# A change to a kernel

A Trainium2 kernel in raw Bass. Each change is traced through the code before it is run; then its result is given, and at the end why.

## The inputs

From the reference program:

~~~python
kernel_name = 'mk_adj_resnorm_d2_adj_r2_2effc1'
_drawn_inputs = setup_inputs
def setup_inputs(seed: int=0):
    np.random.seed(seed)
    _w = jnp.asarray
    def _rec_inputs():
        import jax
        import jax.numpy as jnp
        _gk = jax.random.key(seed)
        x = -0.000929 + 1 * jax.random.normal(jax.random.fold_in(_gk, 1), (8192, 64), jnp.float32)
        _w = (1.0 + jnp.arange(8192, dtype=jnp.float32)) ** (-0.5)
        _w = _w / _w.mean()
        _pij = jnp.clip(0.00195312 * _w[:, None] * _w[None, :], 0.0, 1.0)
        _a = jax.random.uniform(jax.random.fold_in(_gk, 2), (8192, 8192)) < _pij
        _a = jnp.logical_or(_a, jnp.eye(8192, dtype=bool))
        _af = _a.astype(jnp.float32)
        _af = _af * jax.random.uniform(jax.random.fold_in(_gk, 3), (8192, 8192), jnp.float32, 0.05, 1)
        adj = _af
        return (x, adj)
    x, adj = _rec_inputs()
    def _L0_gnn_setup():
        import jax, jax.numpy as jnp
        import numpy as np
        P_DROP = 0.1
        key = jax.random.key(seed)
        k1, k2, k3 = jax.random.split(key, 3)
        N, D = (8192, 64)
        x = jax.random.normal(k1, (N, D), dtype=jnp.float32)
        adj = jax.random.uniform(k2, (N, N), dtype=jnp.float32)
        u = jax.random.uniform(k3, (N, D), dtype=jnp.float32)
        return {'x': x, 'adj': adj, 'u': u}
    _L0_gnn_all = _L0_gnn_setup()
    _L0_gnn_in = {k: v for k, v in _L0_gnn_all.items() if k in ('u',)}
    del _L0_gnn_all
    def _L1_gnn_setup():
        import jax, jax.numpy as jnp
        import numpy as np
        N, D_IN, D_OUT = (8192, 64, 64)
        AVG_DEG = 32.0
        L2_EPS = 1e-12
        key = jax.random.key(seed)
        kx, ka, kw, kb = jax.random.split(key, 4)
        X = jax.random.normal(kx, (N, D_IN), dtype=jnp.float32)
        adj = (jax.random.uniform(ka, (N, N)) < AVG_DEG / N).astype(jnp.float32)
        bound = 1.0 / np.sqrt(2 * D_IN)
        W = jax.random.uniform(kw, (2 * D_IN, D_OUT), dtype=jnp.float32, minval=-bound, maxval=bound)
        b = jax.random.uniform(kb, (D_OUT,), dtype=jnp.float32, minval=-bound, maxval=bound)
        return {'X': X, 'adj': adj, 'W': W, 'b': b}
    _L1_gnn_all = _L1_gnn_setup()
    _L1_gnn_in = {k: v for k, v in _L1_gnn_all.items() if k in ('W', 'b')}
    del _L1_gnn_all
    return {'x': x, 'adj': adj, 'L0_gnn_u': _L0_gnn_in['u'], 'L1_gnn_W': _L1_gnn_in['W'], 'L1_gnn_b': _L1_gnn_in['b']}
def setup_inputs(seed=0):
    import zlib
    import numpy as np
    out = dict(_drawn_inputs(seed))
    spreads = {}
    factors = {'L1_gnn_b': 3.594}
    for name, (base, spread) in spreads.items():
        noise = np.random.default_rng([zlib.crc32(name.encode()), seed]).standard_normal(out[name].shape)
        drawn = base * np.exp(spread * noise) if base else spread * noise
        out[name] = jnp.asarray(drawn.astype(out[name].dtype))
    for name, factor in factors.items():
        out[name] = (out[name] * factor).astype(out[name].dtype)
    return out
~~~

## The kernel

This version passes the check below.

~~~python
from collections import namedtuple
from contextlib import ExitStack
import concourse.bass as bass
from concourse import mybir
N, D, P = 8192, 64, 128
BLK = 512
TPB = BLK // P
NB = N // BLK
P_DROP = 0.1
LN_EPS = 1e-5
L2_EPS = 1e-12
SLOTS = 18
KEPT = 12
DEFER = 13
AHEAD = 8
EARLY = 4
RUN = 2
CHUNKS = 4
STAGE = 4
SHORT = 1
XU_AFTER = (2, 4, 6)
UP_HALVES = {"U": (0, 1, 0, 1), "L": (0, 0, 0, 0), "CU": (1, 1, 1, 1), "C": ()}
Use = namedtuple("Use", "i j slot loads")
def keep_in_sbuf():
    def stay(i, j):
        return range(i, j + 1 if j < DEFER else NB)
    kept, live = set(), [0] * NB
    for i, j in sorted(((i, j) for i in range(NB) for j in range(i, NB)), key=lambda b: (len(stay(*b)), b)):
        if all(live[s] < KEPT for s in stay(i, j)):
            kept.add((i, j))
            for s in stay(i, j):
                live[s] += 1
    return kept
def spread(*lists):
    at = [((n - n % RUN + 0.5) / len(ls), m, x) for m, ls in enumerate(lists) for n, x in enumerate(ls)]
    return [x for _, _, x in sorted(at, key=lambda e: e[:2])]
def step_events(k):
    if k == 0:
        return [("U", j) for j in range(NB)]
    kept = keep_in_sbuf()
    wide = [("U", j) for j in range(k, NB) if (k, j) not in kept]
    band = [("U", j) for j in range(k, NB) if (k, j) in kept]
    low = [("L", j) for j in range(k - 1)]
    pairs = [("C", m, k - 1) for m in range((k + 1) // 2)][::-1] if k - 1 < DEFER else []
    if pairs and k % 2:
        pairs[0] = ("CU",) + pairs[0][1:] + ((band or wide).pop()[1],)
    free = spread(wide, low)
    head, rest = free[:AHEAD], free[AHEAD:]
    hot = [p for p in pairs if all(b in kept or b[0] == k for b in blocks_of(k, p))]
    cold = [p for p in pairs if p not in hot]
    return head + hot[:1] + spread(rest, cold, hot[1:]) + spread(band, [("L", k - 1)])
def closing_order():
    return [NB // 2 - 2, NB // 2 - 1] + list(range(NB // 2 - 3, -1, -1))
def blocks_of(k, ev):
    if ev[0] in "UL":
        return [(k, ev[1])]
    rows = [i for i in (2 * ev[1], 2 * ev[1] + 1) if i <= ev[2]]
    return [(i, ev[2]) for i in rows] + ([(k, ev[3])] if ev[0] == "CU" else [])
def closing_groups(m):
    return [[(i, j) for i in (2 * m, 2 * m + 1) if i <= j] for j in range(max(DEFER, 2 * m), NB)]
def plan():
    kept = keep_in_sbuf()
    groups = [blocks_of(k, ev) for k in range(NB) for ev in step_events(k)]
    groups += [g for m in closing_order() for g in closing_groups(m)]
    order = [b for g in groups for b in g]
    last = {b: n for n, b in enumerate(order)}
    free_at, sums_at, loads_in = [0] * SLOTS, [0] * SLOTS, [0] * SLOTS
    held, uses, loads, sums, met = {}, [], [], 0, set()
    for group in groups:
        begin = len(uses)
        for b in group:
            if b not in held:
                slot = min((s for s in range(SLOTS) if free_at[s] is not None and free_at[s] <= begin),
                           key=lambda s: (free_at[s], s))
                loads.append((b[0], b[1], slot, free_at[slot], sums_at[slot]))
                loads_in[slot] += 1
                free_at[slot] = None
                sums_at[slot] = 0
                held[b] = slot
            slot = held[b]
            if b not in met:
                met.add(b)
                sums += 1
                sums_at[slot] = sums
            uses.append(Use(b[0], b[1], slot, loads_in[slot]))
        for n, b in enumerate(group):
            if begin + n == last[b] or b not in kept:
                free_at[held.pop(b)] = begin + n + 1
    return uses, loads
def graph_layers_kernel(nc: bass.Bass, x: bass.AP, adj: bass.AP, u: bass.AP, w: bass.AP, b: bass.AP, out: bass.AP):
    fp32 = mybir.dt.float32
    ALU = mybir.AluOpType
    ACT = mybir.ActivationFunctionType
    AX = mybir.AxisListType
    PAIRS = NB // 2
    PT = 2 * TPB
    CT = N // P // CHUNKS
    uses, loads = plan()
    events = [step_events(k) for k in range(NB)]
    order = closing_order()
    step_end, group_end, n = [], [], 0
    for k in range(NB):
        for ev in events[k]:
            n += len(blocks_of(k, ev))
            if ev[0] in ("C", "CU"):
                group_end.append(n)
            if ev[0] != "C":
                end = n
        step_end.append(end)
    for m in order:
        n += sum(len(g) for g in closing_groups(m))
        group_end.append(n)
    with ExitStack() as ctx:
        def sb(name, shape):
            return ctx.enter_context(nc.sbuf_tensor(name, shape, fp32))
        def sem(name):
            return ctx.enter_context(nc.semaphore(name))
        adj_slots = sb("adj_slots", [P, SLOTS, TPB, BLK])
        feats = sb("feats", [P, N // P, 2 * D])
        agg2 = sb("agg2", [P, PAIRS, BLK])
        sums = sb("sums", [P, TPB, BLK])
        sums_folded = sb("sums_folded", [P, BLK])
        agg1 = sb("agg1", [P, BLK])
        stat = sb("stat", [P, 8, PT])
        rdeg = sb("rdeg", [P, N // P])
        ident = sb("ident", [P, P])
        ident_two = sb("ident_two", [P, D])
        ones = sb("ones", [P, 1])
        w_par = sb("w_par", [P, 2, 2 * D])
        bias = sb("bias", [P, D])
        psum = ctx.enter_context(nc.psum_tensor("psum", [P, 8, BLK], fp32))
        UP = [psum[:, 0, :], psum[:, 2, :]]
        LOW = [psum[D:2 * D, 1, :], psum[D:2 * D, 3, :]]
        COL = [psum[:, 4, :], psum[:, 5, :]]
        NAT = psum[:, 6, :]
        X1T = psum[:, 7, :]
        operands = [sums[:, 0:2, :], sums[:, 2:4, :]]
        work, squares = (sums_folded[:, n * TPB * D:(n + 1) * TPB * D].rearrange("p (t d) -> p t d", d=D)
                         for n in range(2))
        rows_work, rows_squares = (feats[:, n * PT:(n + 1) * PT, 0:D] for n in range(2))
        results = [agg2[:, m, :].rearrange("p (t d) -> p t d", d=D) for m in range(PAIRS)]
        x_stage = adj_slots[:, SLOTS - STAGE:SLOTS - STAGE // 2].rearrange("p s t n -> p (s t n)")
        u_stage = adj_slots[:, SLOTS - STAGE // 2:].rearrange("p s t n -> p (s t n)")
        slot_loaded = [sem(f"slot_loaded{s}") for s in range(SLOTS)]
        xu_loaded = [sem(f"xu_loaded{c}") for c in range(CHUNKS)]
        const_loaded = sem("const_loaded")
        masked = sem("masked")
        xd_ready = sem("xd_ready")
        consts_made = sem("consts_made")
        block_used = sem("block_used")
        summed = sem("summed")
        folded = sem("folded")
        up_out = sem("up_out")
        low_out = sem("low_out")
        nat_done = sem("nat_done")
        nat_read = sem("nat_read")
        ln_var = sem("ln_var")
        ln_std = sem("ln_std")
        x1_ready = sem("x1_ready")
        col_out = sem("col_out")
        x1t_done = sem("x1t_done")
        x1t_out = sem("x1t_out")
        z_done = sem("z_done")
        z_read = sem("z_read")
        agg_ready = sem("agg_ready")
        sq_ready = sem("sq_ready")
        norm_ready = sem("norm_ready")
        centred = sem("centred")
        squared = sem("squared")
        result_ready = sem("result_ready")
        stored = sem("stored")
        made = sem("made")
        dve_did = sem("dve_did")
        block = ctx.enter_context(nc.Block())
        @block.sync
        def _(sp):
            def load_xu(c):
                part = slice(c * CT * D, (c + 1) * CT * D)
                sp.dma_start(x_stage[:, part], x[:, part]).then_inc(xu_loaded[c], 16)
                sp.dma_start(u_stage[:, part], u[:, part]).then_inc(xu_loaded[c], 16)
            load_xu(0)
            staged = True
            for n, (i, j, slot, used, added) in enumerate(loads):
                if staged and slot >= SLOTS - STAGE:
                    sp.wait_ge(xd_ready, 2 * CHUNKS)
                    staged = False
                if used:
                    sp.wait_ge(block_used, used)
                if added:
                    sp.wait_ge(summed, added)
                sp.dma_start(adj_slots[:, slot], adj[i, j]).then_inc(slot_loaded[slot], 16)
                if n in XU_AFTER:
                    load_xu(1 + XU_AFTER.index(n))
                if n == 8:
                    for par in range(2):
                        own, agg = (1 - par) * D, par * D
                        sp.wait_ge(consts_made, 1)
                        sp.dma_start(w_par[agg:agg + D, par, 0:D], w[D:2 * D, :]).then_inc(const_loaded, 16)
                        sp.dma_start(w_par[own:own + D, par, 0:D], w[D:2 * D, :]).then_inc(const_loaded, 16)
                        sp.dma_start(w_par[own:own + D, par, D:2 * D], w[0:D, :]).then_inc(const_loaded, 16)
                    sp.dma_start(bias[:, :], b.partition_broadcast(P)).then_inc(const_loaded, 16)
        @block.gpsimd
        def _(pool):
            nc.gpsimd.memset(ident[:, :], 0.0).then_inc(made, 1)
            nc.gpsimd.memset(w_par[:, :, :], 0.0).then_inc(made, 1)
            nc.gpsimd.memset(ones[:, :], 1.0).then_inc(made, 1)
            nc.gpsimd.memset(agg2[0:D, 0, :], 0.0).then_inc(made, 1)
            pool.wait_ge(made, 4)
            nc.gpsimd.affine_select(out=ident[:, :], in_=ident[:, :], compare_op=ALU.not_equal, fill=1.0,
                                    base=0, pattern=[[-1, P]], channel_multiplier=1).then_inc(made, 1)
            pool.wait_ge(made, 5)
            nc.gpsimd.tensor_tensor(ident_two[:, :], ident[:, 0:D], ident[:, D:2 * D],
                                    ALU.add).then_inc(consts_made, 1)
        @block.scalar
        def _(act):
            for c in range(CHUNKS):
                tiles = slice(c * CT, (c + 1) * CT)
                part = slice(c * CT * D, (c + 1) * CT * D)
                act.wait_ge(masked, c + 1)
                nc.scalar.activation(feats[:, tiles, 0:D], u_stage[:, part].rearrange("p (t d) -> p t d", d=D),
                                     ACT.Copy, scale=1.0 / (1.0 - P_DROP)).then_inc(xd_ready, 1)
                nc.scalar.copy(feats[:, tiles, D:2 * D],
                               x_stage[:, part].rearrange("p (t d) -> p t d", d=D)).then_inc(xd_ready, 1)
            for k in range(NB):
                act.wait_ge(block_used, step_end[k])
                if k >= 1:
                    act.wait_ge(nat_done, k)
                nc.scalar.copy(agg1[:, :], UP[k % 2]).then_inc(up_out, 1)
                if k >= 1:
                    half = (k % 2) * D
                    nc.scalar.copy(agg2[half:half + D, k // 2, :], LOW[k % 2]).then_inc(low_out, 1)
                act.wait_ge(ln_var, k + 1)
                nc.scalar.activation(stat[:, 3, 0:TPB], stat[:, 2, 0:TPB], ACT.Sqrt).then_inc(ln_std, 1)
            def finish(q):
                act.wait_ge(sq_ready, 2 * q + 1)
                nc.scalar.activation(stat[:, 1, :], stat[:, 0, :], ACT.Sqrt).then_inc(norm_ready, 1)
                act.wait_ge(centred, q + 1)
                nc.scalar.activation(rows_squares, rows_work, ACT.Square).then_inc(squared, 1)
                act.wait_ge(sq_ready, 2 * q + 2)
                nc.scalar.activation(stat[:, 5, :], stat[:, 4, :], ACT.Sqrt).then_inc(norm_ready, 1)
                act.wait_ge(result_ready, q + 1)
                act.dma_start(out[:, order[q] * PT * D:(order[q] + 1) * PT * D],
                              agg2[:, order[q], :]).then_inc(stored, 16)
            for q, m in enumerate(order):
                act.wait_ge(x1t_done, q + 1)
                act.wait_ge(folded, NB)
                if q >= 2:
                    act.wait_ge(z_done, q - 1)
                nc.scalar.copy(operands[q % 2][D:2 * D, 0, :], X1T[D:2 * D, :]).then_inc(x1t_out, 1)
                nc.scalar.copy(operands[q % 2][0:D, 1, :], X1T[0:D, :]).then_inc(x1t_out, 1)
                if q >= 1:
                    finish(q - 1)
            finish(PAIRS - 1)
            act.wait_ge(stored, 16 * PAIRS)
        @block.vector
        def _(dve):
            did = [0]
            def then(ins):
                did[0] += 1
                ins.then_inc(dve_did, 1)
                dve.wait_ge(dve_did, did[0])
            def wide(a, t):
                return a.unsqueeze(2).to_broadcast([P, t, D])
            def mask(c):
                part = slice(c * CT * D, (c + 1) * CT * D)
                dve.wait_ge(xu_loaded[c], 32)
                nc.vector.scalar_tensor_tensor(out=u_stage[:, part], in0=u_stage[:, part], scalar=P_DROP,
                                               in1=x_stage[:, part], op0=ALU.is_ge,
                                               op1=ALU.mult).then_inc(masked, 1)
            use = iter(uses)
            added = [0]
            grouped = [0]
            opening = []
            def add_rows(v):
                dve.wait_ge(slot_loaded[v.slot], 16 * v.loads)
                if len(opening) < 2:
                    opening.append(v)
                if opening == [v]:
                    return
                blk = adj_slots[:, v.slot]
                if added[0]:
                    dve.wait_ge(summed, added[0])
                if opening[-1] == v:
                    if v.i >= 1:
                        dve.wait_ge(folded, v.i)
                    nc.vector.tensor_tensor(sums[:, :, :], adj_slots[:, opening[0].slot], blk,
                                            ALU.add).then_inc(summed, 2)
                    added[0] += 2
                else:
                    nc.vector.tensor_tensor(sums[:, :, :], sums[:, :, :], blk, ALU.add).then_inc(summed, 1)
                    added[0] += 1
            def fold_rows(k):
                opening.clear()
                dve.wait_ge(summed, added[0])
                then(nc.vector.tensor_tensor(sums[:, 0:2, :], sums[:, 0:2, :], sums[:, 2:4, :], ALU.add))
                if k >= 1:
                    dve.wait_ge(nat_done, k)
                    dve.wait_ge(x1_ready, k)
                nc.vector.tensor_tensor(sums_folded[:, :], sums[:, 0, :], sums[:, 1, :],
                                        ALU.add).then_inc(folded, 1)
            def centre_and_square(h, sq, total, t):
                then(nc.vector.tensor_reduce(total, h, AX.X, ALU.add))
                then(nc.vector.scalar_tensor_tensor(out=h, in0=wide(total, t), scalar=-1.0 / D, in1=h,
                                                    op0=ALU.mult, op1=ALU.add))
                then(nc.vector.tensor_tensor(sq, h, h, ALU.mult))
                then(nc.vector.tensor_reduce(total, sq, AX.X, ALU.add))
            def norm_rows(k):
                tiles = slice(k * TPB, (k + 1) * TPB)
                h = work
                agg = NAT[:, 0:TPB * D].rearrange("p (t d) -> p t d", d=D)
                dve.wait_ge(nat_done, k + 1)
                dve.wait_ge(xd_ready, 2 * CHUNKS)
                if k >= 1:
                    dve.wait_ge(x1_ready, k)
                then(nc.vector.tensor_tensor(h, agg, feats[:, tiles, D:2 * D], ALU.add))
                then(nc.vector.tensor_scalar(rdeg[:, tiles], NAT[:, TPB * D:TPB * D + TPB], 1.0, 1.0,
                                             ALU.add, ALU.max))
                nc.vector.reciprocal(rdeg[:, tiles], rdeg[:, tiles]).then_inc(nat_read, 1)
                centre_and_square(h, squares, stat[:, 0, 0:TPB], TPB)
                nc.vector.tensor_scalar(stat[:, 2, 0:TPB], stat[:, 0, 0:TPB], 1.0 / D, LN_EPS, ALU.mult,
                                        ALU.add).then_inc(ln_var, 1)
                dve.wait_ge(ln_std, k + 1)
                then(nc.vector.reciprocal(stat[:, 5, 0:TPB], stat[:, 3, 0:TPB]))
                nc.vector.tensor_tensor(feats[:, tiles, D:2 * D], h, wide(stat[:, 5, 0:TPB], TPB),
                                        ALU.mult).then_inc(x1_ready, 1)
            def add_column(m, j):
                g = grouped[0]
                top = 2 * D if 2 * m + 1 <= j else D
                row = min(j, 2 * m + 1)
                dve.wait_ge(block_used, group_end[g])
                if row >= 1:
                    dve.wait_ge(low_out, row)
                else:
                    dve.wait_ge(consts_made, 1)
                if g:
                    dve.wait_ge(col_out, g)
                nc.vector.tensor_tensor(agg2[0:top, m, :], COL[g % 2][0:top, :], agg2[0:top, m, :],
                                        ALU.add).then_inc(col_out, 1)
                grouped[0] += 1
            mask(0)
            for k in range(NB):
                for e, ev in enumerate(events[k]):
                    if e == EARLY and k >= 1:
                        norm_rows(k - 1)
                    if ev[0] in ("C", "CU"):
                        vs = [next(use) for _ in range(len(blocks_of(k, ev)))]
                        add_column(ev[1], ev[2])
                        if ev[0] == "CU":
                            add_rows(vs[-1])
                    else:
                        add_rows(next(use))
                    if k == 0 and e in XU_AFTER:
                        mask(1 + XU_AFTER.index(e))
                fold_rows(k)
            norm_rows(NB - 1)
            def normalise(q):
                m = order[q]
                tiles = slice(m * PT, (m + 1) * PT)
                z = psum[:, 2 * (q % 2):2 * (q % 2) + 2, :].rearrange("p r (c w) -> p (r c) w", w=2 * D)
                own = feats[:, tiles, D:2 * D]
                dve.wait_ge(z_done, q + 1)
                if q >= 1:
                    dve.wait_ge(result_ready, q)
                then(nc.vector.tensor_tensor(rows_work, z[:, :, 0:D], wide(rdeg[:, tiles], PT), ALU.mult))
                nc.vector.tensor_tensor(rows_work, z[:, :, D:2 * D], rows_work, ALU.add).then_inc(z_read, 1)
                dve.wait_ge(z_read, q + 1)
                then(nc.vector.tensor_tensor(rows_work, rows_work,
                                             bias[:, :].unsqueeze(1).to_broadcast([P, PT, D]), ALU.add))
                then(nc.vector.scalar_tensor_tensor(out=rows_squares, in0=rows_work, scalar=0.0,
                                                    in1=rows_work, op0=ALU.max, op1=ALU.mult))
                then(nc.vector.tensor_reduce(stat[:, 0, :], rows_squares, AX.X, ALU.add))
                nc.vector.tensor_scalar(stat[:, 0, :], stat[:, 0, :], L2_EPS * L2_EPS, None,
                                        ALU.max).then_inc(sq_ready, 1)
                dve.wait_ge(norm_ready, 2 * q + 1)
                then(nc.vector.reciprocal(stat[:, 2, :], stat[:, 1, :]))
                then(nc.vector.scalar_tensor_tensor(out=rows_work, in0=rows_work, scalar=0.0,
                                                    in1=wide(stat[:, 2, :], PT), op0=ALU.max, op1=ALU.mult))
                then(nc.vector.tensor_tensor(rows_work, rows_work, own, ALU.add))
                then(nc.vector.tensor_reduce(stat[:, 3, :], rows_work, AX.X, ALU.add))
                nc.vector.scalar_tensor_tensor(out=rows_work, in0=wide(stat[:, 3, :], PT), scalar=-1.0 / D,
                                               in1=rows_work, op0=ALU.mult, op1=ALU.add).then_inc(centred, 1)
            def finish(q):
                dve.wait_ge(squared, q + 1)
                then(nc.vector.tensor_reduce(stat[:, 3, :], rows_squares, AX.X, ALU.add))
                nc.vector.tensor_scalar(stat[:, 4, :], stat[:, 3, :], 1.0 / D, LN_EPS, ALU.mult,
                                        ALU.add).then_inc(sq_ready, 1)
                dve.wait_ge(norm_ready, 2 * q + 2)
                then(nc.vector.reciprocal(stat[:, 6, :], stat[:, 5, :]))
                nc.vector.tensor_tensor(results[order[q]], rows_work, wide(stat[:, 6, :], PT),
                                        ALU.mult).then_inc(result_ready, 1)
            grouped_in_steps = grouped[0]
            dve.wait_ge(x1_ready, NB)
            dve.wait_ge(block_used, step_end[-1])
            dve.wait_ge(const_loaded, 7 * 16)
            def close_columns(q):
                g, m = grouped[0], order[q]
                dve.wait_ge(block_used, group_end[g])
                dve.wait_ge(col_out, grouped_in_steps)
                dve.wait_ge(low_out, NB - 1)
                if q >= 2:
                    dve.wait_ge(z_done, q - 1)
                nc.vector.tensor_tensor(operands[q % 2][0:D, 0, :], COL[g % 2][0:D, :], agg2[0:D, m, :],
                                        ALU.add).then_inc(agg_ready, 1)
                nc.vector.tensor_tensor(operands[q % 2][D:2 * D, 1, :], COL[g % 2][D:2 * D, :],
                                        agg2[D:2 * D, m, :], ALU.add).then_inc(agg_ready, 1)
                grouped[0] += 1
            for q in range(PAIRS):
                if q == SHORT:
                    close_columns(q)
                    normalise(q - 1)
                elif q >= 1:
                    normalise(q - 1)
                    close_columns(q)
                else:
                    close_columns(q)
                if q >= 1:
                    finish(q - 1)
            normalise(PAIRS - 1)
            finish(PAIRS - 1)
        @block.tensor
        def _(pe):
            use = iter(uses)
            grouped = [0]
            known = [0]
            def x1_known(j):
                if j >= known[0]:
                    known[0] = j + 1
                    pe.wait_ge(x1_ready, j + 1)
            def arrived(v):
                pe.wait_ge(slot_loaded[v.slot], 16 * v.loads)
                return adj_slots[:, v.slot]
            def up(k, v, halves, seen, todo):
                blk = arrived(v)
                if v.i == 0 and v.j % (NB // CHUNKS) == 0:
                    pe.wait_ge(xd_ready, 2 * (v.j // (NB // CHUNKS)) + 2)
                for t, h in enumerate(halves):
                    todo[h] -= 1
                    yield nc.tensor.matmul(UP[k % 2][h * D:(h + 1) * D, :], feats[:, v.j * TPB + t, 0:D],
                                           blk[:, t, :], start=not seen[h], stop=not todo[h])
                    seen[h] = True
            def column(bank, v, seen, last):
                blk = arrived(v)
                h = v.i % 2
                for t in range(TPB):
                    yield nc.tensor.matmul(bank[h * D:(h + 1) * D, :], feats[:, v.j * TPB + t, D:2 * D],
                                           blk[:, t, :], start=not seen[h], stop=last and t == TPB - 1)
                    seen[h] = True
            def turn_back(k):
                pe.wait_ge(up_out, k + 1)
                if k >= 1:
                    pe.wait_ge(nat_read, k)
                else:
                    pe.wait_ge(consts_made, 1)
                for c in range(TPB):
                    for h in range(2):
                        nodes = slice(c * P + h * D, c * P + (h + 1) * D)
                        nc.tensor.matmul(NAT[h * D:(h + 1) * D, c * D:(c + 1) * D], agg1[:, nodes],
                                         ident_two[:, :], start=True, stop=True)
                pe.wait_ge(folded, k + 1)
                for c in range(TPB):
                    for h in range(2):
                        nodes = slice(c * P + h * D, c * P + (h + 1) * D)
                        done = nc.tensor.matmul(NAT[h * D:(h + 1) * D, TPB * D + c:TPB * D + c + 1],
                                                sums_folded[:, nodes], ones[:, :], start=True, stop=True)
                done.then_inc(nat_done, 1)
            for k in range(NB):
                if k >= 3:
                    pe.wait_ge(low_out, k - 2)
                seen = [False, False]
                todo = [0, 0]
                for ev in events[k]:
                    for h in UP_HALVES[ev[0]]:
                        todo[h] += 1
                assert min(todo) > 0
                lows, lows_todo = 0, TPB * k
                for e, ev in enumerate(events[k]):
                    if e == EARLY and k >= 1:
                        turn_back(k - 1)
                    if ev[0] == "U":
                        for done in up(k, next(use), UP_HALVES["U"], seen, todo):
                            pass
                        done.then_inc(block_used, 1)
                    elif ev[0] == "L":
                        v = next(use)
                        x1_known(v.j)
                        for t, _ in enumerate(up(k, v, UP_HALVES["L"], seen, todo)):
                            done = nc.tensor.matmul(LOW[k % 2], feats[:, v.j * TPB + t, D:2 * D],
                                                    adj_slots[:, v.slot, t, :],
                                                    start=not lows, stop=lows == lows_todo - 1)
                            lows += 1
                        done.then_inc(block_used, 1)
                    else:
                        g = grouped[0]
                        vs = [next(use) for _ in range(len(blocks_of(k, ev)))]
                        x1_known(ev[2])
                        if g >= 2:
                            pe.wait_ge(col_out, g - 1)
                        fresh = [False, False]
                        one = column(COL[g % 2], vs[0], fresh, True)
                        two = (up(k, vs[1], UP_HALVES["CU"], seen, todo) if ev[0] == "CU"
                               else column(COL[g % 2], vs[1], fresh, True))
                        for done_one, done in zip(one, two):
                            pass
                        done_one.then_inc(block_used, 1)
                        done.then_inc(block_used, 1)
                        grouped[0] += 1
            def turn_x1(q):
                m = order[q]
                x1_known(2 * m + 1)
                if q >= 1:
                    pe.wait_ge(x1t_out, 2 * q)
                for c in range(TPB):
                    for par in range(2):
                        half = (1 - par) * D
                        done = nc.tensor.matmul(X1T[half:half + D, c * P:(c + 1) * P],
                                                feats[:, (2 * m + par) * TPB + c, D:2 * D], ident[:, :],
                                                start=True, stop=True)
                done.then_inc(x1t_done, 1)
            def times_w(q):
                pe.wait_ge(agg_ready, 2 * q + 2)
                pe.wait_ge(x1t_out, 2 * q + 2)
                if q >= 2:
                    pe.wait_ge(z_read, q - 1)
                for par in range(2):
                    for c in range(TPB):
                        for h in range(2):
                            nodes = slice(c * P + h * D, c * P + (h + 1) * D)
                            done = nc.tensor.matmul(psum[h * D:(h + 1) * D, 2 * (q % 2) + par, c * P:(c + 1) * P],
                                                    operands[q % 2][:, par, nodes],
                                                    w_par[:, par, :], start=True, stop=True)
                done.then_inc(z_done, 1)
            pe.wait_ge(const_loaded, 7 * 16)
            in_steps = grouped[0]
            for q, m in enumerate(order):
                turn_x1(q)
                g = grouped[0]
                if q >= 2:
                    pe.wait_ge(agg_ready, 2 * (q - 1))
                else:
                    pe.wait_ge(col_out, in_steps - 1 + q)
                fresh = [False, False]
                ended = 0
                for pair in closing_groups(m):
                    j = pair[0][1]
                    vs = [next(use) for _ in pair]
                    x1_known(j)
                    runs = [column(COL[g % 2], v, fresh, j == NB - 1) for v in vs]
                    for dones in zip(*runs):
                        pass
                    for done in dones:
                        done.then_inc(block_used, 1)
                    if ended < 2 <= ended + len(pair):
                        if q == 0:
                            turn_back(NB - 1)
                        else:
                            times_w(q - 1)
                    ended += len(pair)
                grouped[0] += 1
            times_w(PAIRS - 1)
def kernel(x, adj, L0_gnn_u, L1_gnn_W, L1_gnn_b):
    import numpy as np
    import concourse.bacc as bacc
    from concourse.bass_utils import run_bass_kernel_spmd
    def by_tiles(a):
        return np.ascontiguousarray(np.asarray(a).reshape(N // P, P, D).transpose(1, 0, 2)).reshape(P, -1)
    nc = bacc.Bacc("TRN2", target_bir_lowering=False, num_devices=1)
    arrays = {
        "x": by_tiles(x),
        "adj": np.ascontiguousarray(
            np.asarray(adj).reshape(NB, BLK, NB, TPB, P).transpose(0, 2, 4, 3, 1)),
        "u": by_tiles(L0_gnn_u),
        "w": np.ascontiguousarray(L1_gnn_W),
        "b": np.ascontiguousarray(L1_gnn_b),
    }
    args = [nc.dram_tensor(f"in_{name}", a.shape, mybir.dt.float32, kind="ExternalInput").ap()
            for name, a in arrays.items()]
    out = nc.dram_tensor("out", (P, N // P * D), mybir.dt.float32, kind="ExternalOutput").ap()
    graph_layers_kernel(nc, *args, out)
    r = run_bass_kernel_spmd(nc, [{f"in_{name}": a for name, a in arrays.items()}], core_ids=[0])
    got = r.results[0]["out"]
    return np.ascontiguousarray(got.reshape(P, N // P, D).transpose(1, 0, 2)).reshape(N, D)
~~~

## The check

Each version is built for the chip and then run in the instruction-level simulator with its race detector on. The run must end, and the outputs must be finite and agree with the reference within bounds. A version can fail by a data race, a semaphore race, a deadlock, NaN or inf, wrong values, a read of memory that it has not written, or a refusal by the build. The simulator fills memory that was never written with NaN and refuses most reads of bytes that still belong to an earlier tile. The race detector takes semaphore waits and drains, with what follows from them, as order. Queue order serves between TensorE's matmuls and transposes, except in the row-tile case below; on another engine it does not order a compute instruction's write after an earlier compute instruction's read, whatever the distance. It also counts as data races, when nothing orders them, two engines on one PSUM bank and 32-partition quadrant, reads included; two matmuls from different row tiles of one tiling mode into one bank and quadrant; and two Pool instructions in which different Q7 cores both read or both write the same 16 partitions, the cores being counted from each operand's start partition. A wait on an engine's compute instruction covers its earlier compute instructions. Most reads of SBUF or PSUM bytes last written under another tensor's name are refused, padding included.

## Change 1, to the kernel above

~~~diff
--- before.py
+++ after.py
@@ -64,24 +64,19 @@
     groups += [g for m in closing_order() for g in closing_groups(m)]
     order = [b for g in groups for b in g]
     last = {b: n for n, b in enumerate(order)}
-    free_at, sums_at, loads_in = [0] * SLOTS, [0] * SLOTS, [0] * SLOTS
-    held, uses, loads, sums, met = {}, [], [], 0, set()
+    free_at, loads_in = [0] * SLOTS, [0] * SLOTS
+    held, uses, loads = {}, [], []
     for group in groups:
         begin = len(uses)
         for b in group:
             if b not in held:
                 slot = min((s for s in range(SLOTS) if free_at[s] is not None and free_at[s] <= begin),
                            key=lambda s: (free_at[s], s))
-                loads.append((b[0], b[1], slot, free_at[slot], sums_at[slot]))
+                loads.append((b[0], b[1], slot, free_at[slot]))
                 loads_in[slot] += 1
                 free_at[slot] = None
-                sums_at[slot] = 0
                 held[b] = slot
             slot = held[b]
-            if b not in met:
-                met.add(b)
-                sums += 1
-                sums_at[slot] = sums
             uses.append(Use(b[0], b[1], slot, loads_in[slot]))
         for n, b in enumerate(group):
             if begin + n == last[b] or b not in kept:
@@ -118,24 +113,24 @@
         adj_slots = sb("adj_slots", [P, SLOTS, TPB, BLK])
         feats = sb("feats", [P, N // P, 2 * D])
         agg2 = sb("agg2", [P, PAIRS, BLK])
-        sums = sb("sums", [P, TPB, BLK])
-        sums_folded = sb("sums_folded", [P, BLK])
+        closing_operands = sb("closing_operands", [P, TPB, BLK])
+        norm_scratch = sb("norm_scratch", [P, BLK])
         agg1 = sb("agg1", [P, BLK])
         stat = sb("stat", [P, 8, PT])
-        rdeg = sb("rdeg", [P, N // P])
+        lead = sb("lead", [P, N // P])
         ident = sb("ident", [P, P])
         ident_two = sb("ident_two", [P, D])
-        ones = sb("ones", [P, 1])
-        w_par = sb("w_par", [P, 2, 2 * D])
-        bias = sb("bias", [P, D])
+        w_par = sb("w_par", [P, 2, 2 * D + 1])
+        w_lead = sb("w_lead", [P, 2, D])
         psum = ctx.enter_context(nc.psum_tensor("psum", [P, 8, BLK], fp32))
         UP = [psum[:, 0, :], psum[:, 2, :]]
         LOW = [psum[D:2 * D, 1, :], psum[D:2 * D, 3, :]]
         COL = [psum[:, 4, :], psum[:, 5, :]]
-        NAT = psum[:, 6, :]
+        NAT = psum[:, 6, 0:TPB * D]
+        DEG = psum[:, 6, TPB * D:TPB * D + PT]
         X1T = psum[:, 7, :]
-        operands = [sums[:, 0:2, :], sums[:, 2:4, :]]
-        work, squares = (sums_folded[:, n * TPB * D:(n + 1) * TPB * D].rearrange("p (t d) -> p t d", d=D)
+        operands = [closing_operands[:, 0:2, :], closing_operands[:, 2:4, :]]
+        work, squares = (norm_scratch[:, n * TPB * D:(n + 1) * TPB * D].rearrange("p (t d) -> p t d", d=D)
                          for n in range(2))
         rows_work, rows_squares = (feats[:, n * PT:(n + 1) * PT, 0:D] for n in range(2))
         results = [agg2[:, m, :].rearrange("p (t d) -> p t d", d=D) for m in range(PAIRS)]
@@ -143,13 +138,13 @@
         u_stage = adj_slots[:, SLOTS - STAGE // 2:].rearrange("p s t n -> p (s t n)")
         slot_loaded = [sem(f"slot_loaded{s}") for s in range(SLOTS)]
         xu_loaded = [sem(f"xu_loaded{c}") for c in range(CHUNKS)]
-        const_loaded = sem("const_loaded")
+        w_loaded = sem("w_loaded")
+        w_shifted = sem("w_shifted")
+        bias_loaded = sem("bias_loaded")
         masked = sem("masked")
         xd_ready = sem("xd_ready")
         consts_made = sem("consts_made")
         block_used = sem("block_used")
-        summed = sem("summed")
-        folded = sem("folded")
         up_out = sem("up_out")
         low_out = sem("low_out")
         nat_done = sem("nat_done")
@@ -162,6 +157,7 @@
         x1t_out = sem("x1t_out")
         z_done = sem("z_done")
         z_read = sem("z_read")
+        deg_read = sem("deg_read")
         agg_ready = sem("agg_ready")
         sq_ready = sem("sq_ready")
         norm_ready = sem("norm_ready")
@@ -180,14 +176,12 @@
                 sp.dma_start(u_stage[:, part], u[:, part]).then_inc(xu_loaded[c], 16)
             load_xu(0)
             staged = True
-            for n, (i, j, slot, used, added) in enumerate(loads):
+            for n, (i, j, slot, used) in enumerate(loads):
                 if staged and slot >= SLOTS - STAGE:
                     sp.wait_ge(xd_ready, 2 * CHUNKS)
                     staged = False
                 if used:
                     sp.wait_ge(block_used, used)
-                if added:
-                    sp.wait_ge(summed, added)
                 sp.dma_start(adj_slots[:, slot], adj[i, j]).then_inc(slot_loaded[slot], 16)
                 if n in XU_AFTER:
                     load_xu(1 + XU_AFTER.index(n))
@@ -195,20 +189,25 @@
                     for par in range(2):
                         own, agg = (1 - par) * D, par * D
                         sp.wait_ge(consts_made, 1)
-                        sp.dma_start(w_par[agg:agg + D, par, 0:D], w[D:2 * D, :]).then_inc(const_loaded, 16)
-                        sp.dma_start(w_par[own:own + D, par, 0:D], w[D:2 * D, :]).then_inc(const_loaded, 16)
-                        sp.dma_start(w_par[own:own + D, par, D:2 * D], w[0:D, :]).then_inc(const_loaded, 16)
-                    sp.dma_start(bias[:, :], b.partition_broadcast(P)).then_inc(const_loaded, 16)
+                        sp.dma_start(w_par[agg:agg + D, par, 0:D], w[D:2 * D, :]).then_inc(w_loaded, 16)
+                        sp.dma_start(w_par[own:own + D, par, 0:D], w[D:2 * D, :]).then_inc(w_loaded, 16)
+                        sp.dma_start(w_par[own:own + D, par, D:2 * D], w[0:D, :]).then_inc(w_loaded, 16)
+                    sp.dma_start(w_lead[:, 0, :], w[D, :].partition_broadcast(P)).then_inc(w_loaded, 16)
+                    sp.dma_start(w_lead[:, 1, :], w[0, :].partition_broadcast(P)).then_inc(w_loaded, 16)
+                if n == 8 + NB:
+                    sp.wait_ge(w_shifted, 5)
+                    for par in range(2):
+                        own = (1 - par) * D
+                        sp.dma_start(w_par[own:own + 1, par, D:2 * D], b.unsqueeze(0)).then_inc(bias_loaded, 16)
         @block.gpsimd
         def _(pool):
             nc.gpsimd.memset(ident[:, :], 0.0).then_inc(made, 1)
             nc.gpsimd.memset(w_par[:, :, :], 0.0).then_inc(made, 1)
-            nc.gpsimd.memset(ones[:, :], 1.0).then_inc(made, 1)
             nc.gpsimd.memset(agg2[0:D, 0, :], 0.0).then_inc(made, 1)
-            pool.wait_ge(made, 4)
+            pool.wait_ge(made, 3)
             nc.gpsimd.affine_select(out=ident[:, :], in_=ident[:, :], compare_op=ALU.not_equal, fill=1.0,
                                     base=0, pattern=[[-1, P]], channel_multiplier=1).then_inc(made, 1)
-            pool.wait_ge(made, 5)
+            pool.wait_ge(made, 4)
             nc.gpsimd.tensor_tensor(ident_two[:, :], ident[:, 0:D], ident[:, D:2 * D],
                                     ALU.add).then_inc(consts_made, 1)
         @block.scalar
@@ -243,7 +242,6 @@
                               agg2[:, order[q], :]).then_inc(stored, 16)
             for q, m in enumerate(order):
                 act.wait_ge(x1t_done, q + 1)
-                act.wait_ge(folded, NB)
                 if q >= 2:
                     act.wait_ge(z_done, q - 1)
                 nc.scalar.copy(operands[q % 2][D:2 * D, 0, :], X1T[D:2 * D, :]).then_inc(x1t_out, 1)
@@ -267,37 +265,18 @@
                 nc.vector.scalar_tensor_tensor(out=u_stage[:, part], in0=u_stage[:, part], scalar=P_DROP,
                                                in1=x_stage[:, part], op0=ALU.is_ge,
                                                op1=ALU.mult).then_inc(masked, 1)
-            use = iter(uses)
-            added = [0]
             grouped = [0]
-            opening = []
-            def add_rows(v):
-                dve.wait_ge(slot_loaded[v.slot], 16 * v.loads)
-                if len(opening) < 2:
-                    opening.append(v)
-                if opening == [v]:
-                    return
-                blk = adj_slots[:, v.slot]
-                if added[0]:
-                    dve.wait_ge(summed, added[0])
-                if opening[-1] == v:
-                    if v.i >= 1:
-                        dve.wait_ge(folded, v.i)
-                    nc.vector.tensor_tensor(sums[:, :, :], adj_slots[:, opening[0].slot], blk,
-                                            ALU.add).then_inc(summed, 2)
-                    added[0] += 2
-                else:
-                    nc.vector.tensor_tensor(sums[:, :, :], sums[:, :, :], blk, ALU.add).then_inc(summed, 1)
-                    added[0] += 1
-            def fold_rows(k):
-                opening.clear()
-                dve.wait_ge(summed, added[0])
-                then(nc.vector.tensor_tensor(sums[:, 0:2, :], sums[:, 0:2, :], sums[:, 2:4, :], ALU.add))
-                if k >= 1:
-                    dve.wait_ge(nat_done, k)
-                    dve.wait_ge(x1_ready, k)
-                nc.vector.tensor_tensor(sums_folded[:, :], sums[:, 0, :], sums[:, 1, :],
-                                        ALU.add).then_inc(folded, 1)
+            def shift_weights():
+                dve.wait_ge(consts_made, 1)
+                for half in range(2):
+                    nc.vector.memset(w_par[half * D:half * D + 1, :, 2 * D:], 1.0).then_inc(w_shifted, 1)
+                dve.wait_ge(w_loaded, 8 * 16)
+                lead2 = w_lead[:, 0, :].unsqueeze(1).to_broadcast([P, 2, D])
+                nc.vector.tensor_tensor(w_par[:, :, 0:D], w_par[:, :, 0:D], lead2, ALU.subtract).then_inc(w_shifted, 1)
+                for par in range(2):
+                    own = slice((1 - par) * D, (2 - par) * D)
+                    nc.vector.tensor_tensor(w_par[own, par, D:2 * D], w_par[own, par, D:2 * D], w_lead[own, 1, :],
+                                            ALU.subtract).then_inc(w_shifted, 1)
             def centre_and_square(h, sq, total, t):
                 then(nc.vector.tensor_reduce(total, h, AX.X, ALU.add))
                 then(nc.vector.scalar_tensor_tensor(out=h, in0=wide(total, t), scalar=-1.0 / D, in1=h,
@@ -307,21 +286,22 @@
             def norm_rows(k):
                 tiles = slice(k * TPB, (k + 1) * TPB)
                 h = work
-                agg = NAT[:, 0:TPB * D].rearrange("p (t d) -> p t d", d=D)
+                agg = NAT.rearrange("p (t d) -> p t d", d=D)
                 dve.wait_ge(nat_done, k + 1)
                 dve.wait_ge(xd_ready, 2 * CHUNKS)
                 if k >= 1:
                     dve.wait_ge(x1_ready, k)
-                then(nc.vector.tensor_tensor(h, agg, feats[:, tiles, D:2 * D], ALU.add))
-                then(nc.vector.tensor_scalar(rdeg[:, tiles], NAT[:, TPB * D:TPB * D + TPB], 1.0, 1.0,
-                                             ALU.add, ALU.max))
-                nc.vector.reciprocal(rdeg[:, tiles], rdeg[:, tiles]).then_inc(nat_read, 1)
+                nc.vector.tensor_tensor(h, agg, feats[:, tiles, D:2 * D], ALU.add).then_inc(nat_read, 1)
+                dve.wait_ge(nat_read, k + 1)
+                then(nc.vector.memset(feats[:, tiles, D:D + 1], 1.0))
                 centre_and_square(h, squares, stat[:, 0, 0:TPB], TPB)
                 nc.vector.tensor_scalar(stat[:, 2, 0:TPB], stat[:, 0, 0:TPB], 1.0 / D, LN_EPS, ALU.mult,
                                         ALU.add).then_inc(ln_var, 1)
                 dve.wait_ge(ln_std, k + 1)
                 then(nc.vector.reciprocal(stat[:, 5, 0:TPB], stat[:, 3, 0:TPB]))
-                nc.vector.tensor_tensor(feats[:, tiles, D:2 * D], h, wide(stat[:, 5, 0:TPB], TPB),
+                then(nc.vector.tensor_tensor(lead[:, tiles], h[:, :, 0], stat[:, 5, 0:TPB], ALU.mult))
+                nc.vector.tensor_tensor(feats[:, tiles, D + 1:2 * D], h[:, :, 1:D],
+                                        stat[:, 5, 0:TPB].unsqueeze(2).to_broadcast([P, TPB, D - 1]),
                                         ALU.mult).then_inc(x1_ready, 1)
             def add_column(m, j):
                 g = grouped[0]
@@ -343,29 +323,26 @@
                     if e == EARLY and k >= 1:
                         norm_rows(k - 1)
                     if ev[0] in ("C", "CU"):
-                        vs = [next(use) for _ in range(len(blocks_of(k, ev)))]
                         add_column(ev[1], ev[2])
-                        if ev[0] == "CU":
-                            add_rows(vs[-1])
-                    else:
-                        add_rows(next(use))
                     if k == 0 and e in XU_AFTER:
                         mask(1 + XU_AFTER.index(e))
-                fold_rows(k)
+                if k == 0:
+                    shift_weights()
             norm_rows(NB - 1)
             def normalise(q):
                 m = order[q]
                 tiles = slice(m * PT, (m + 1) * PT)
                 z = psum[:, 2 * (q % 2):2 * (q % 2) + 2, :].rearrange("p r (c w) -> p (r c) w", w=2 * D)
-                own = feats[:, tiles, D:2 * D]
+                own = feats[:, tiles, D + 1:2 * D]
                 dve.wait_ge(z_done, q + 1)
                 if q >= 1:
                     dve.wait_ge(result_ready, q)
-                then(nc.vector.tensor_tensor(rows_work, z[:, :, 0:D], wide(rdeg[:, tiles], PT), ALU.mult))
+                nc.vector.tensor_scalar(stat[:, 7, :], DEG, 1.0, None, ALU.max).then_inc(deg_read, 1)
+                dve.wait_ge(deg_read, q + 1)
+                then(nc.vector.reciprocal(stat[:, 7, :], stat[:, 7, :]))
+                then(nc.vector.tensor_tensor(rows_work, z[:, :, 0:D], wide(stat[:, 7, :], PT), ALU.mult))
                 nc.vector.tensor_tensor(rows_work, z[:, :, D:2 * D], rows_work, ALU.add).then_inc(z_read, 1)
                 dve.wait_ge(z_read, q + 1)
-                then(nc.vector.tensor_tensor(rows_work, rows_work,
-                                             bias[:, :].unsqueeze(1).to_broadcast([P, PT, D]), ALU.add))
                 then(nc.vector.scalar_tensor_tensor(out=rows_squares, in0=rows_work, scalar=0.0,
                                                     in1=rows_work, op0=ALU.max, op1=ALU.mult))
                 then(nc.vector.tensor_reduce(stat[:, 0, :], rows_squares, AX.X, ALU.add))
@@ -375,7 +352,8 @@
                 then(nc.vector.reciprocal(stat[:, 2, :], stat[:, 1, :]))
                 then(nc.vector.scalar_tensor_tensor(out=rows_work, in0=rows_work, scalar=0.0,
                                                     in1=wide(stat[:, 2, :], PT), op0=ALU.max, op1=ALU.mult))
-                then(nc.vector.tensor_tensor(rows_work, rows_work, own, ALU.add))
+                then(nc.vector.tensor_tensor(rows_work[:, :, 0], rows_work[:, :, 0], lead[:, tiles], ALU.add))
+                then(nc.vector.tensor_tensor(rows_work[:, :, 1:D], rows_work[:, :, 1:D], own, ALU.add))
                 then(nc.vector.tensor_reduce(stat[:, 3, :], rows_work, AX.X, ALU.add))
                 nc.vector.scalar_tensor_tensor(out=rows_work, in0=wide(stat[:, 3, :], PT), scalar=-1.0 / D,
                                                in1=rows_work, op0=ALU.mult, op1=ALU.add).then_inc(centred, 1)
@@ -391,7 +369,6 @@
             grouped_in_steps = grouped[0]
             dve.wait_ge(x1_ready, NB)
             dve.wait_ge(block_used, step_end[-1])
-            dve.wait_ge(const_loaded, 7 * 16)
             def close_columns(q):
                 g, m = grouped[0], order[q]
                 dve.wait_ge(block_used, group_end[g])
@@ -454,14 +431,8 @@
                 for c in range(TPB):
                     for h in range(2):
                         nodes = slice(c * P + h * D, c * P + (h + 1) * D)
-                        nc.tensor.matmul(NAT[h * D:(h + 1) * D, c * D:(c + 1) * D], agg1[:, nodes],
-                                         ident_two[:, :], start=True, stop=True)
-                pe.wait_ge(folded, k + 1)
-                for c in range(TPB):
-                    for h in range(2):
-                        nodes = slice(c * P + h * D, c * P + (h + 1) * D)
-                        done = nc.tensor.matmul(NAT[h * D:(h + 1) * D, TPB * D + c:TPB * D + c + 1],
-                                                sums_folded[:, nodes], ones[:, :], start=True, stop=True)
+                        done = nc.tensor.matmul(NAT[h * D:(h + 1) * D, c * D:(c + 1) * D], agg1[:, nodes],
+                                                ident_two[:, :], start=True, stop=True)
                 done.then_inc(nat_done, 1)
             for k in range(NB):
                 if k >= 3:
@@ -521,15 +492,23 @@
                 pe.wait_ge(x1t_out, 2 * q + 2)
                 if q >= 2:
                     pe.wait_ge(z_read, q - 1)
+                if q >= 1:
+                    pe.wait_ge(deg_read, q)
+                else:
+                    pe.wait_ge(nat_read, NB)
                 for par in range(2):
                     for c in range(TPB):
                         for h in range(2):
                             nodes = slice(c * P + h * D, c * P + (h + 1) * D)
-                            done = nc.tensor.matmul(psum[h * D:(h + 1) * D, 2 * (q % 2) + par, c * P:(c + 1) * P],
+                            nc.tensor.matmul(psum[h * D:(h + 1) * D, 2 * (q % 2) + par, c * P:(c + 1) * P],
                                                     operands[q % 2][:, par, nodes],
-                                                    w_par[:, par, :], start=True, stop=True)
+                                                    w_par[:, par, 0:2 * D], start=True, stop=True)
+                            done = nc.tensor.matmul(DEG[h * D:(h + 1) * D, par * TPB + c:par * TPB + c + 1],
+                                                    operands[q % 2][:, par, nodes],
+                                                    w_par[:, par, 2 * D:], start=True, stop=True)
                 done.then_inc(z_done, 1)
-            pe.wait_ge(const_loaded, 7 * 16)
+            pe.wait_ge(w_shifted, 5)
+            pe.wait_ge(bias_loaded, 2 * 16)
             in_steps = grouped[0]
             for q, m in enumerate(order):
                 turn_x1(q)
~~~

### Trace

1. Hunks in order.
 - `plan` drops `sums`, `met`, `sums_at`; load tuples go from five fields to four.
 - `sums` becomes `closing_operands`, `sums_folded` becomes `norm_scratch`, `rdeg` becomes `lead`; `ones` and `bias` go; `w_par` becomes [P,2,129]; `w_lead` [P,2,64] is new; bank 6 is split into `NAT` (columns 0-255) and `DEG` (256-263).
 - Semaphores: `const_loaded`, `summed`, `folded` go; `w_loaded`, `w_shifted`, `bias_loaded`, `deg_read` come.
 - SP: no `summed` wait; eight weight DMAs at n=8, two bias DMAs at n=24.
 - Pool: one memset fewer, waits 3 and 4.
 - ACT: no `folded` wait.
 - DVE: row sums removed; `shift_weights`; `norm_rows` puts 1.0 in feature column 0 and saves the true value in `lead`; `normalise` reads `DEG`.
 - PE: the row-sum matmuls leave `turn_back`; `times_w` adds `DEG` matmuls and waits.

2. Algebra. A layer-norm row sums to zero, so x1[0] = -sum of the others, and x1@W = sum over d>=1 of x1[d](W[d]-W[0]). The same holds for adj@x1. `w_par[:, :, 0:D]` minus `w[D,:]` does this for the neighbour weights in both halves, and leaves row 0 exactly zero. The own block `D:2*D` minus `w[0,:]` likewise; its row 0 then receives `b`. With x1's column 0 equal to 1, that row adds the bias once, outside the degree scaling. The agg half of `D:2*D` stays zero from the Pool memset.

3. Degree. Row 0 of the agg half is sum_j adj[i,j]*1; row 0 of the own half is 1. Column 2D of `w_par` is 1.0 on partitions 0 and 64, so `DEG` = deg + 1, and `max` with 1.0 equals the old `ALU.add, ALU.max`. Does the aggregate cover every j? L takes j<k, C takes j<13 for rows i<=j, and closing takes the remaining j up to 15, the same blocks that form the neighbour sum. The residual restores feature 0 through `lead` and features 1-63 through `own` of 63 columns. Values agree to fp32 rounding.

4. Weight-setup counts. `w_loaded`: 3*2+2 = 8 DMAs, 128, matching `dve.wait_ge(w_loaded, 8 * 16)`. `w_shifted`: 2 memsets + 1 + 2 = 5, matching both waits. `bias_loaded`: 32. Only full totals are waited on; the Trainium skill's DMA page says an intermediate count does not tell which bytes landed, and none is used here.

5. Does a writer of `w_par` race? Pool memset, then `consts_made`; SP and DVE both wait on it. The column-2D memsets touch bytes disjoint from the DMAs into columns 0-127. The subtractions follow 128. The three subtractions and two memsets write disjoint bytes. The bias DMAs overwrite subtracted rows only after `sp.wait_ge(w_shifted, 5)`. PE waits for both totals before closing. Closed.

6. Does SP at n=24 hang? DVE reaches `shift_weights` after four masks, needing chunks sent at n=0, 2, 4, 6 and weights at n=8. It needs nothing from PE. SP's n=14 staging wait needs only masks and ACT copies. Blocks before n=24 depend on `block_used`, which step 0 supplies from loaded blocks. No cycle.

7. Removed waits on adjacency slots. The DVE no longer reads loaded blocks, so only PE readers remain, and `block_used` covers them. Staging slots 14-17 keep `sp.wait_ge(xd_ready, 2 * CHUNKS)`, and ACT's copies follow `masked`. The `folded` waits protected `sums` and `sums_folded`. `closing_operands` is now a separate tensor: ACT writes [64:128,0] and [0:64,1], DVE the other two quarters, so every byte is written before `times_w`. Reuse at q>=2 keeps the `z_done` wait on both writers.

8. `norm_rows(k)`. `h` is rewritten after `x1_ready` k, which follows the last reads of `work`; `squares` was read under `then`. The first add reads `feats[..., D:2*D]` and increments `nat_read`; the DVE waits k+1 before the memset of column D. Could PE read that column early? L, C and closing reads go through `x1_known`, whose increment comes after the memset and the final write. Shapes: `lead[:, tiles]`, `h[:, :, 0]` and `stat` are [128,4]; the product is [128,4,63]. Column D keeps its 1.0.

9. Bank 6. `turn_back(k)` overwrites `NAT` after `nat_read` k; the sole NAT read is now the incrementing instruction. `nat_done` sits on the last of eight NAT matmuls, so `agg1` reuse by ACT stays ordered. `times_w(0)` waits `nat_read` 16. For q>=1 it waits `deg_read` q, the read in `normalise(q-1)`. DVE's read waits `z_done` q+1, attached to the last `DEG` matmul. All matmuls contract over 128 rows, so different row tiles do not arise. Each `DEG` write is a single start-and-stop group, so clearing bits harms nothing.

10. Does `deg_read` create a cycle? PE in q=1 issues `times_w(0)` after one or two closing blocks; DVE runs `close_columns(1)`, then `normalise(0)` sets `deg_read` 1. PE in q=2 issues `times_w(1)` needing 1. At q=2 DVE runs `normalise(1)`, which needs `z_done` 2, before `close_columns(2)`. `times_w(2)` needs 2, already given. Last: `times_w(7)` needs 7 from `normalise(6)`, issued before `close_columns(7)`. It advances.

11. `stat[:, 7, :]`: rows 0-6 were used, 7 is free. The write is followed by the `deg_read` wait, the reciprocal and the multiply both under `then`, so the next pair's write is safe. `DEG`'s 8 columns times two 64-partition halves are all written by `par`, `c`, `h`.

12. Space, bytes per partition: 147456+32768+16384+8192+2048+2048+256+256+512+256+1032+512 = 211720. The usable space is about 208 KiB, leaving about 1,100; rounding 1032 upward is easily absorbed. Four-byte alignment holds at `w_par` offset 516.

13. Operand legality. The [128,1] moving operand and 64x1 output match the shape of the removed `ones` matmuls. The own-half subtraction starts both inputs in the same quadrant. One PSUM input per DVE instruction. In `w[D, :].partition_broadcast(P)`, `w[D, :]` is one-dimensional like `b`; `b.unsqueeze(0)` is [1,64]. No leftover use of `ones`, `rdeg`, `bias`, `folded` or `const_loaded` remains.

14. No fault was found. The riskiest new access is `DEG` in bank 6, shared with `NAT`; `pe.wait_ge(deg_read, q)`, `pe.wait_ge(nat_read, NB)` and the DVE's `z_done` wait close it. The forecast is a pass, with a little doubt left for builder details of the new access patterns.

Verdict before the run: it passes the check (chance of passing: 88 in 100).

### Result

The version passed the check.

## Why change 1 passed

A near version failed with a data race:

~~~text
RaceCondition: Serialization hazard (Pool instruction with Q7 core 0 writing SBUF partitions 64-79 then Pool instruction with Q7 core 4 writing SBUF partitions 64-79): the earlier instruction is Pool instruction #11 and engine Pool is only synchronized with Pool instructions through #7 when the current instruction issues; two Q7 cores both reading, or both writing, the same 16 SBUF partitions at the same time can corrupt data and hang the Pool engine (seen on trn2 hardware). Make the Pool engine wait for the earlier instruction's completion before it issues the current one.
Earlier instruction:
[cut]
~~~

From that version to this one (the hunks that bear on the fault; 5 others are left out):

~~~diff
--- before.py
+++ after.py
@@ -195,5 +196,5 @@
                     sp.dma_start(w_lead[:, 1, :], w[0, :].partition_broadcast(P)).then_inc(w_loaded, 16)
                 if n == 8 + NB:
-                    sp.wait_ge(w_shifted, 3)
+                    sp.wait_ge(w_shifted, 5)
                     for par in range(2):
                         own = (1 - par) * D
@@ -205,10 +206,7 @@
             nc.gpsimd.memset(agg2[0:D, 0, :], 0.0).then_inc(made, 1)
             pool.wait_ge(made, 3)
-            for par in range(2):
-                nc.gpsimd.memset(w_par[0:1, par, 2 * D:], 1.0).then_inc(made, 1)
-                nc.gpsimd.memset(w_par[D:D + 1, par, 2 * D:], 1.0).then_inc(made, 1)
             nc.gpsimd.affine_select(out=ident[:, :], in_=ident[:, :], compare_op=ALU.not_equal, fill=1.0,
                                     base=0, pattern=[[-1, P]], channel_multiplier=1).then_inc(made, 1)
-            pool.wait_ge(made, 8)
+            pool.wait_ge(made, 4)
             nc.gpsimd.tensor_tensor(ident_two[:, :], ident[:, 0:D], ident[:, D:2 * D],
                                     ALU.add).then_inc(consts_made, 1)
@@ -270,4 +268,7 @@
             grouped = [0]
             def shift_weights():
+                dve.wait_ge(consts_made, 1)
+                for half in range(2):
+                    nc.vector.memset(w_par[half * D:half * D + 1, :, 2 * D:], 1.0).then_inc(w_shifted, 1)
                 dve.wait_ge(w_loaded, 8 * 16)
                 lead2 = w_lead[:, 0, :].unsqueeze(1).to_broadcast([P, 2, D])
~~~

The place most easily broken is the writing of the 1.0 entries on partitions 0 and 64 of `w_par`. The near version wrote them on Pool, with `nc.gpsimd.memset(w_par[D:D + 1, par, 2 * D:], 1.0)`. That operand starts at partition 64, so core 0 serves partitions 64-79. The next Pool instruction, `affine_select` on `ident[:, :]`, starts at partition 0, so core 4 serves 64-79. Nothing waited between them: the earlier wait was `pool.wait_ge(made, 3)`, and the next, at 8, stood after `affine_select`.

The message names core 0, then core 4, both writing 64-79, with Pool synchronized through #7 only. Instruction #11 is likely the last of the four one-row memsets and the later one `affine_select`; the message prints neither name.

The deciding rule is in the check and the message: two cores may not both write the same 16 partitions unordered. The Trainium skill's GPSIMD page agrees that consecutive Pool instructions are no barrier between cores.

In this version `nc.vector.memset(w_par[half * D:half * D + 1, :, 2 * D:], 1.0)` does the writing on VectorE, after `dve.wait_ge(consts_made, 1)`. Every remaining Pool operand starts at partition 0, so each core keeps its own partitions. `w_shifted` now counts 2+1+2 = 5, which `sp.wait_ge(w_shifted, 5)` matches.

The trace in hindsight. The forecast was right. Steps 4 and 5 came nearest to the deciding lines: they count the two VectorE memsets and order them after `consts_made`. No step asks which Q7 cores the Pool operands use, so the hazard of the near version was not closed.

Step 10 is false in "after one or two closing blocks": at q=1 the pair is m=7, whose groups hold one block (j=14) and two (j=15), so `times_w(0)` comes after three. Its no-cycle conclusion stands. Step 6 is inexact in "chunks sent at n=0, 2, 4, 6": `load_xu(0)` stands before the load loop, and only the other three chunks follow n=2, 4 and 6. Its conclusion stands too.

Step 9's bank 6 order holds: at q=1 `close_columns` precedes `normalise(0)`, so `agg_ready` does not cover that `DEG` read and `deg_read` does. The pass settles step 14's doubt about the new access patterns for build and simulator; a chip was not run.

To carry over. When small constant writes are put on Pool at a start partition other than 0, count the Q7 cores from that start and look for a completion wait before the neighbouring Pool instruction that writes the same 16 partitions through another core.
